# A change to a kernel

A Trainium2 kernel in Tile for eight cores. Each change is traced through the code before it is run; then its result is given, and at the end why.

## The inputs

From the reference program:

~~~python
kernel_name = 'mk_seq_postln_d2_jaxref_r4_c0d7a4'
~~~

The reference program's inputs, by name, type and shape, before any split over the cores:

~~~text
L0_attn_x: bfloat16 [4, 1024, 256]
L0_attn_Wq: bfloat16 [256, 256]
L0_attn_Wk: bfloat16 [256, 256]
L0_attn_Wv: bfloat16 [256, 256]
L0_attn_Wo: bfloat16 [256, 256]
L0_attn_Wg: bfloat16 [16, 256]
L0_attn_bg: bfloat16 [16]
L0_ffn_router_DE: bfloat16 [256, 8]
L0_ffn_w_in_shared_FD: bfloat16 [512, 256]
L0_ffn_w_out_shared_DF: bfloat16 [256, 512]
L0_ffn_w_swiglu_FD: bfloat16 [512, 256]
L0_ffn_w_in_eDF: bfloat16 [8, 256, 512]
L0_ffn_w_swiglu_eDF: bfloat16 [8, 256, 512]
L0_ffn_w_out_eFD: bfloat16 [8, 512, 256]
L1_attn_Wk: bfloat16 [256, 256]
L1_attn_bk: bfloat16 [256]
L1_attn_Wq: bfloat16 [256, 256]
L1_attn_bq: bfloat16 [256]
L1_attn_Wv: bfloat16 [256, 256]
L1_attn_bv: bfloat16 [256]
L1_attn_Wlr: bfloat16 [256, 1]
L1_attn_blr: bfloat16 [1]
L1_attn_W1: bfloat16 [256, 256]
L1_attn_b1: bfloat16 [256]
L1_attn_W2: bfloat16 [256, 256]
L1_attn_b2: bfloat16 [256]
L1_ffn_W1: bfloat16 [1024, 256]
L1_ffn_b1: bfloat16 [1024]
L1_ffn_W2: bfloat16 [256, 1024]
L1_ffn_b2: bfloat16 [256]
~~~

## The kernel

This version passes the check below. Parts that the changes do not touch are left out, as marked.

~~~python
import numpy as np
import ml_dtypes
import concourse.bass as bass
from concourse import mybir
BF = mybir.dt.bfloat16
F32 = mybir.dt.float32
AF = mybir.ActivationFunctionType
OP = mybir.AluOpType
AX = mybir.AxisListType
P = 128
def input_shard_spec():
    return {"L0_attn_x": (("core_a", "core_b"), None, None)}
def _consts():
    r = np.arange(P)
    ident = np.eye(P)
# ... lines 16 to 18 left out
    ones = np.ones((P, P))
# ... lines 20 to 23 left out
    same = (r[:, None] // 64 == r[None, :] // 64) * 1.0
# ... lines 25 to 28 left out
def kernel(tc, ins, outs):
    nc = tc.nc
    G = [list(range(8))]
    V, S, T, PL = nc.vector, nc.scalar, nc.tensor, nc.gpsimd
# ... lines 33 to 35 left out
    with ExitStack() as es:
        cp = es.enter_context(tc.sbuf_pool(name="cst", bufs=1))
        sb = es.enter_context(tc.sbuf_pool(name="sb", bufs=1))
        wk = es.enter_context(tc.sbuf_pool(name="wk", bufs=2))
# ... lines 40 to 43 left out
        s1p = ses.enter_context(tc.sbuf_pool(name="s1p", bufs=1))
        s1w = ses.enter_context(tc.sbuf_pool(name="s1w", bufs=2))
        pps = {t: es.enter_context(tc.tile_pool(name="ps" + t, bufs=n, space=bass.MemoryType.PSUM))
               for t, n in (("a", 3), ("b", 3), ("y", 2))}
        def psa(shape, dt=F32, tag="a"):
            return pps[tag].tile(shape, dt, tag=tag, name="ps_" + tag)
        def t_(name, shape, dt=BF, pool=None, tag=None):
            return (pool or sb).tile(shape, dt, name=name, tag=tag or name)
# ... lines 52 to 56 left out
        cc = ces.enter_context(tc.collective(replica_groups=G, shared_outs=[g2r[:], g1r[:], w2n[:], w1n[:]], sems=4))
# ... lines 58 to 64 left out
        def ldw(name, key, eng, pool=None):
            w = ins[key]
            n, d = w.shape
            tl = t_(name, [P, n // P, d], pool=pool)
            eng.dma_start(out=tl[:], in_=w[:, :].rearrange("(o p) d -> p o d", p=P))
            return tl
        def bcast_row(name, key, n, eng, dt=BF):
            tl = t_(name, [P, n], dt)
            src = ins[key]
            eng.dma_start(out=tl[:], in_=src[:].unsqueeze(0).broadcast_to([P, n]))
            return tl
        def col(name, key, n, eng):
            tl = t_(name, [P, n // P])
            eng.dma_start(out=tl[:], in_=ins[key][:].rearrange("(o p) -> p o", p=P))
            return tl
        xp = t_("xp", [P, 4, 256], pool=s1p)
        xo = t_("xo", [P, 4, 256], pool=s1p)
        nc.scalar.dma_start(out=cst[:], in_=cst_d[:, :])
        wg_n = t_("wg_n", [16, 256], pool=s1p)
        nc.gpsimd.dma_start(out=wg_n[:], in_=ins["L0_attn_Wg"][:, :])
        bg_b = bcast_row("bg_b", "L0_attn_bg", 16, nc.gpsimd)
        nc.sync.dma_start(out=xo[:], in_=x_in[0, bass.ds(half * 512, 512), :].rearrange("(t p) d -> p t d", p=P))
        wk_n = ldw("wk_n", "L0_attn_Wk", nc.scalar, s1p)
        wv_n = ldw("wv_n", "L0_attn_Wv", nc.scalar, s1p)
        wq_n = ldw("wq_n", "L0_attn_Wq", nc.sync, s1p)
        nc.scalar.preload_act_table_set("natural_log_exp_and_others")
        nc.sync.dma_start(out=xp[:], in_=x_in[0, 0:512, :].rearrange("(t p) d -> p t d", p=P))
        wo_n = ldw("wo_n", "L0_attn_Wo", nc.sync, s1p)
        rt = t_("rt", [P, 2, 8])
        nc.sync.dma_start(out=rt[:], in_=ins["L0_ffn_router_DE"][:, :].rearrange("(k p) e -> p k e", p=P))
        nc.sync.dma_start(out=flag[:], in_=flag_d[bass.ds(half, 1), :].rearrange("a p -> p a"))
        ident = cst[:, 0:P]
# ... lines 97 to 99 left out
        ones = cst[:, 4 * P:5 * P]
# ... lines 101 to 107 left out
        wsi_n = ldw("wsi_n", "L0_ffn_w_in_shared_FD", nc.sync, m2)
        wss_n = ldw("wss_n", "L0_ffn_w_swiglu_FD", nc.sync, m2)
        wso_n = ldw("wso_n", "L0_ffn_w_out_shared_DF", nc.sync, m2)
# ... lines 111 to 113 left out
        for e in range(8):
            nc.sync.dma_start(out=win[:, e], in_=ins["L0_ffn_w_in_eDF"][e].rearrange("(k p) f -> p k f", p=P))
            nc.sync.dma_start(out=wsw[:, e], in_=ins["L0_ffn_w_swiglu_eDF"][e].rearrange("(k p) f -> p k f", p=P))
            nc.sync.dma_start(out=wou[:, e], in_=ins["L0_ffn_w_out_eFD"][e].rearrange("(k p) d -> p k d", p=P))
        lwk = ldw("lwk", "L1_attn_Wk", nc.sync)
        lwv = t_("lwv", [P, 2, 257])
        nc.sync.dma_start(out=lwv[:, :, 0:256], in_=ins["L1_attn_Wv"][:, :].rearrange("(k p) d -> p k d", p=P))
        nc.sync.dma_start(out=lwv[:, :, 256:257], in_=ins["L1_attn_Wlr"][:, :].rearrange("(k p) d -> p k d", p=P))
        lw1 = ldw("lw1", "L1_attn_W1", nc.sync)
        lw2 = ldw("lw2", "L1_attn_W2", nc.sync)
        lwq = ldw("lwq", "L1_attn_Wq", nc.sync)
        bk_c = col("bk_c", "L1_attn_bk", 256, nc.gpsimd)
# ... lines 126 to 138 stand in the diff
        nc.sync.dma_start(out=lw1s[:], in_=ins["L1_attn_W1"][bass.ds(r0, 128), bass.ds(c0, 64)])
        nc.sync.dma_start(out=lw2s[:], in_=ins["L1_attn_W2"][bass.ds(r0, 128), bass.ds(c0, 64)])
        def transpose_w(dst, src, no, nk, evac, tag="a", scale=None):
            per = 8
            jobs = [(k, o) for k in range(nk) for o in range(no)]
            dflat = dst.rearrange("p k c -> p (k c)")
            for i in range(0, len(jobs), per):
                grp = jobs[i:i + per]
                ps = psa([P, 8 * P], BF, tag)
                for j, (k, o) in enumerate(grp):
                    T.transpose(ps[:, j * P:(j + 1) * P], src[:, o, k * P:(k + 1) * P], ident)
                n = len(grp) * P
                b = i * P
                evac(dflat[:, b:b + n], ps[:, 0:n])
        def ev_v(o, i):
            V.tensor_copy(o, i)
        def ev_s(o, i):
            S.copy(o, i)
        def phi2(dst, ps):
            n = ps.shape[-1]
            tmp = s1w.tile([P, n], BF, name="phA", tag="phA")
            rl = s1w.tile([P, n], BF, name="phB", tag="phB")
            S.activation(tmp[:], ps, AF.Exp)
            S.activation(rl[:], ps, AF.Relu)
            V.scalar_tensor_tensor(dst, tmp[:], 1.0, rl[:], OP.min, OP.add)
        def phi(dst, ps):
            n = ps.shape[-1]
            tmp = s1w.tile([P, n], BF, name="phA", tag="phA")
            S.activation(tmp[:], ps, AF.Exp)
            V.tensor_scalar(tmp[:], tmp[:], 1.0, None, OP.min)
            V.scalar_tensor_tensor(dst, ps, 1.0, tmp[:], OP.add, OP.max)
        mhalf = t_("mhalf", [P, 4], F32, pool=cp)
        PL.memset(mhalf[:], -0.5)
        def ln_stats(src, mv, rs):
            st = wk.tile([P, 6], F32, name="ln_st", tag="ln_st")
            V.bn_stats(st[:], src)
            V.bn_aggr(mv, st[:])
            V.tensor_scalar(rs, mv[:, 1:2], 1e-5, None, OP.add)
            PL.tensor_tensor(rs, rs, mhalf[:, 0:1], OP.pow)
        def layernorm(src, dst):
            mv = wk.tile([P, 2], F32, name="ln_mv", tag="ln_mv")
            rs = wk.tile([P, 1], F32, name="ln_rs", tag="ln_rs")
            ln_stats(src, mv[:], rs[:])
            V.tensor_scalar(dst, src, mv[:, 0:1], rs[:], OP.subtract, OP.mult)
        xr = t_("xr", [P, 2, 272], pool=s1p)
        V.memset(xr[:], 0.0)
        veo = [t_("veo%d" % c, [P, 2, 2, 288], pool=s1p) for c in range(4)]
        for c in range(4):
            V.memset(veo[c][:], 0.0)
        wkT = t_("wkT", [P, 2, 256], pool=s1p)
        wvT = t_("wvT", [P, 2, 256], pool=s1p)
# ... lines 190 to 195 left out
        ps = psa([P, 2, 16], BF)
# ... lines 197 to 224 left out
        ps = psa([P, 512], BF)
# ... lines 226 to 240 left out
        transpose_w(wvT[:], wv_n[:], 2, 2, ev_s)
        def par(ap):
            return ap.rearrange("p a c -> p (a c)")[:, 0:2 * 304 - 32].rearrange("p c -> p c")
        def vview(c, hl):
            f = veo[c][:, hl].rearrange("p a c -> p (a c)")
            o = []
            for b in range(2):
                s = f[:, b * 288:b * 288 + 256].rearrange("p (g x) -> p g x", x=32)
                o.append(s[:, :, b * 16:b * 16 + 16])
            return o
        for c in range(4):
# ... lines 252 to 254 left out
            pv = ps[:].rearrange("p (g x) -> p g x", x=32)
            hi, lo = vview(c, 0), vview(c, 1)
            for b in range(2):
                S.copy(hi[b], pv[:, :, b * 16:b * 16 + 16])
            for b in range(2):
                V.tensor_sub(lo[b], pv[:, :, b * 16:b * 16 + 16], hi[b])
        eqT = t_("eqT", [P, 2, 512], pool=s1p)
        qdT = t_("qdT", [P, 2, 512], pool=s1p)
        lgE = t_("lgE", [P, 64, 16], pool=s1p)
        S.copy(lgE[:], lgb[:, 4:8, :].rearrange("p a b -> p (a b)").unsqueeze(2).broadcast_to([P, 64, 16]))
# ... lines 265 to 271 left out
        for k in range(2):
            PL.tensor_copy(xr[:, k, k * P:(k + 1) * P], ident)
            PL.tensor_copy(xr[:, k, 256:264], rt[:, k, :])
        ps = psa([P, 4, 128], BF)
        for k in range(2):
            for o in range(2):
                T.transpose(ps[:, 2 * k + o, :], wo_n[:, o, k * P:(k + 1) * P], ident)
        S.copy(woT[:, :, 0:256], ps[:].rearrange("p (k o) c -> p k (o c)", k=2))
        ps = psa([P, 3, 8])
        for k in range(2):
            for o in range(2):
                T.matmul(ps[:, k, :], lhsT=wo_n[:, o, k * P:(k + 1) * P], rhs=rt[:, o, :], start=(o == 0), stop=(o == 1))
        for o in range(2):
            T.matmul(ps[:, 2, :], lhsT=ones, rhs=rt[:, o, :], start=(o == 0), stop=(o == 1))
        csr = t_("csr", [P, 8], F32)
        S.copy(csr[:], ps[:, 2, :])
        S.copy(woT[:, :, 256:264], ps[:, 0:2, :])
        V.tensor_sub(woT[:, :, 264:272], ps[:, 0:2, :], woT[:, :, 256:264])
        x1 = t_("x1", [P, 4, 256])
        x1T = t_("x1T", [P, 2, 512], pool=m2)
# ... lines 292 to 297 stand in the diff
        def gather(base, c, tp=None):
            oh = m2w.tile([P, 8, 64], BF, name="oh%d" % c, tag="oh%d" % c)
            ohg = m2w.tile([P, 8, 64], BF, name="ohg", tag="ohg")
            V.tensor_tensor(oh[:], iota[:, base:base + 64].unsqueeze(1).broadcast_to([P, 8, 64]),
                            r1[:, c, :].unsqueeze(2).broadcast_to([P, 8, 64]), OP.is_equal)
            V.tensor_mul(ohg[:], oh[:], gtb[:, c, :].unsqueeze(2).broadcast_to([P, 8, 64]))
            for a in range(2):
                ps = psa([P, 8, 64])
                T.matmul(ps[:], lhsT=x1[:, c, a * P:(a + 1) * P], rhs=ohg[:], start=True, stop=True)
                S.copy(xg[:, a, :, c, :], ps[:])
# ... lines 308 to 318 left out
        def ph_e(c):
            V.scalar_tensor_tensor(tm[:, c, :], csr[:], mv1[:, c, 0:1], scr[:, c, 8:16], OP.mult, OP.subtract)
            V.tensor_sub(sc[:, c, :], scr[:, c, 0:8], tm[:, c, :])
            V.max(m8[:, c, :], sc[:, c, :])
            V.tensor_scalar(msk[:, c, :], sc[:, c, :], m8[:, c, 1:2], None, OP.is_ge)
            ps = psa([P, 8])
            T.matmul(ps[:], lhsT=trs, rhs=msk[:, c, :], start=True, stop=True)
            V.tensor_scalar(nrs[:, c:c + 1], rs1[:, c:c + 1], -1.0, None, OP.mult)
            S.activation(gt[:, c, :], sc[:, c, :], AF.Exp, scale=nrs[:, c:c + 1])
            V.tensor_scalar(gt[:, c, :], gt[:, c, :], 1.0, None, OP.add)
            V.reciprocal(gt[:, c, :], gt[:, c, :])
            V.tensor_copy(gtb[:, c, :], gt[:, c, :])
            V.scalar_tensor_tensor(r1[:, c, :], ps[:], 1.0, msk[:, c, :], OP.add, OP.mult)
            gather(0, c)
        Dms, Phs, yhs = {}, {}, {}
        late = []
        def ph_a(c):
            B = Bs[c]
            Dm = s1w.tile([P, 16, 64], F32, name="Dm", tag="Dm")
            for j in range(2):
                ps = psa([P, 8, 64])
                T.matmul(ps[:], lhsT=aftb, rhs=B[:, 8 * j:8 * j + 8, :], start=True, stop=False)
                T.matmul(ps[:], lhsT=ident, rhs=n64.unsqueeze(1).broadcast_to([P, 8, 64]), start=False, stop=True)
                S.activation(Dm[:, 8 * j:8 * j + 8, :], ps[:], AF.Exp)
            Dms[c] = Dm
        def ph_b(c):
            Dm = Dms[c]
            Dv = Dm[:].rearrange("s (a r b) t -> s r a b t", a=2, r=4)
            tk = slice(c * P, (c + 1) * P)
# ... lines 348 to 358 left out
            for g in range(2):
                gs = slice(8 * g, 8 * g + 8)
# ... lines 361 to 380 left out
        def ph_d(c):
            yhl = yhs[c]
            tk = slice(c * P, (c + 1) * P)
            ps = psa([P, 272], tag="y")
            for k in range(2):
                T.matmul(ps[:], lhsT=xoT[:, k, tk], rhs=xr[:, k, :], start=(k == 0), stop=False)
# ... lines 387 to 390 left out
            late.append(V.tensor_copy(scr[:, c, :], ps[:, 256:272]))
            V.tensor_scalar(x1[:, c, :], ps[:, 0:256], mv1[:, c, 0:1], rs1[:, c:c + 1], OP.subtract, OP.mult)
            ps = psa([P, 2, 128], BF)
            for a in range(2):
                T.transpose(ps[:, a, :], x1[:, c, a * P:(a + 1) * P], ident)
            S.copy(x1T[:, :, tk], ps[:])
# ... lines 397 to 401 left out
        transpose_w(xpT[:], xp[:], 4, 2, ev_s)
        gates(xpT, 0)
        vall = t_("vall", [P, 4, 256], pool=s1p)
        for t in range(0, 4, 2):
# ... lines 406 to 409 left out
            S.copy(vall[:, t:t + 2, :], ps[:])
        ps = psa([P, 8, 16])
        for c in range(4):
            T.matmul(ps[:, c, :], lhsT=aft, rhs=lgb[:, c, :], start=True, stop=(c == 3))
            for d in range(c + 1, 4):
                T.matmul(ps[:, c, :], lhsT=ones, rhs=lgb[:, d, :], start=False, stop=(d == 3))
        T.matmul(ps[:, 4:8, :], lhsT=aftb, rhs=lgb[:, 4:8, :], start=True, stop=True)
        eS = t_("eS", [P, 8, 16], pool=s1p)
        S.activation(eS[:], ps[:], AF.Exp)
        kd = t_("kd", [P, 8, 16, 16], pool=s1p)
        for t in range(0, 8, 2):
            ps = psa([P, 2, 256])
            for u in range(2):
                xT = xpT if t < 4 else xoT
                c = ((t + u) % 4) * P
                for k in range(2):
                    T.matmul(ps[:, u, :], lhsT=xT[:, k, c:c + P], rhs=wkT[:, k, :], start=(k == 0), stop=(k == 1))
            ka = s1w.tile([P, 512], BF, name="ka", tag="ka")
            phi2(ka[:], ps[:].rearrange("p a b -> p (a b)"))
            eng = PL if t < 4 else V
            eng.tensor_tensor(kd[:, t:t + 2].rearrange("p a b c -> p (a b) c"),
# ... lines 431 to 443 stand in the diff
            c, j = i // 2, 64 * (i % 2)
            ps = psa([P, 2, 128])
            for h in range(2):
# ... lines 447 to 452 stand in the diff
        run("a2 b1")
        wsiT = t_("wsiT", [P, 2, 512], pool=m2)
        wssT = t_("wssT", [P, 2, 512], pool=m2)
        wsoT = t_("wsoT", [P, 4, 256], pool=m2)
# ... lines 457 to 462 stand in the diff
        V.tensor_reduce(cmax[:], ps[:], AX.X, OP.max)
        V.tensor_copy(cmxi[:], cmax[:])
        ses.close()
        m2b = mes.enter_context(tc.sbuf_pool(name="m2b", bufs=1, reuse_waits="tile"))
        m2c = mes.enter_context(tc.sbuf_pool(name="m2c", bufs=2, reuse_waits="tile"))
        oe = t_("oe", [P, 8, 2, 256], pool=m2b)
        ovf = t_("ovf", [P, 4, 256], pool=m2b)
        PL.memset(ovf[:], 0.0)
        def transp(c):
            q0 = 64 * (c % 2)
            ps = psa([P, 8, 128], BF)
# ... lines 474 to 479 stand in the diff
            if xe is None:
                xe = xg[:, :, e].rearrange("p k a b -> p k (a b)")
            hT = m2c.tile([P, 4, 256], BF, name="hT", tag="hT")
            for fh in range(2):
                p1 = psa([P, 2, 256])
                p2 = psa([P, 2, 256], tag="b")
                for f in range(2):
                    ff = (2 * fh + f) * P
                    for k in range(2):
# ... lines 489 to 499 stand in the diff
            ps = psa([P, 2, 256], tag="y")
            for j in range(2):
                for f in range(4):
                    T.matmul(ps[:, j, :], lhsT=hT[:, f, j * P:(j + 1) * P], rhs=wo_[:, f, :], start=(f == 0), stop=(f == 3))
            S.copy(oe[:, e] if dst is None else dst, ps[:])
        def scatter(ps, c, first, last):
            q0 = 64 * (c % 2)
            for e in range(8):
                T.matmul(ps[:], lhsT=ohT[q0:q0 + 64, c // 2, e, :], rhs=oe[q0:q0 + 64, e, c // 2, :],
                         start=(first and e == 0), stop=(last and e == 7))
        hs = t_("hs", [P, 4, 512], pool=m2)
        for f in range(4):
            p1 = psa([P, 512])
            for k in range(2):
                T.matmul(p1[:], lhsT=wsiT[:, k, f * P:(f + 1) * P], rhs=x1T[:, k, :], start=(k == 0), stop=(k == 1))
            p2 = psa([P, 512], tag="b")
            for k in range(2):
                T.matmul(p2[:], lhsT=wssT[:, k, f * P:(f + 1) * P], rhs=x1T[:, k, :], start=(k == 0), stop=(k == 1))
# ... lines 518 to 523 stand in the diff
            if prev is not None:
                expert_out(e - 1, prev)
# ... lines 526 to 532 stand in the diff
            V.memset(ovs[:], 0.0)
            with tc.For_i(0, 8, 1) as e:
                ee = bass.ds(e, 1)
                xo_e = t_("xo_e", [P, 2, 4, 64], pool=m2b)
                oT_e = t_("oT_e", [P, 2, 128], pool=m2b)
                oo_e = t_("oo_e", [P, 2, 256], pool=m2b)
                wa = t_("wa", [P, 2, 512], pool=m2b)
                wb = t_("wb", [P, 2, 512], pool=m2b)
                wc = t_("wc", [P, 4, 256], pool=m2b)
                V.tensor_copy(wa[:], win[:, ee, :, :].rearrange("p a k f -> p (a k) f"))
                V.tensor_copy(wb[:], wsw[:, ee, :, :].rearrange("p a k f -> p (a k) f"))
                V.tensor_copy(wc[:], wou[:, ee, :, :].rearrange("p a k f -> p (a k) f"))
                for c in range(4):
                    q0 = 64 * (c % 2)
                    oh = m2c.tile([P, 64], BF, name="ohf", tag="ohf")
                    ohg = m2c.tile([P, 64], BF, name="ohfg", tag="ohfg")
                    V.tensor_tensor(oh[:], iota[:, 64:128], r1[:, c, ee].broadcast_to([P, 64]), OP.is_equal)
                    V.tensor_tensor(ohg[:], oh[:], gtb[:, c, ee].broadcast_to([P, 64]), OP.mult)
                    for a in range(2):
                        ps = psa([P, 64])
                        T.matmul(ps[:], lhsT=x1[:, c, a * P:(a + 1) * P], rhs=ohg[:], start=True, stop=True)
                        S.copy(xo_e[:, a, c, :], ps[:])
                    ps = psa([P, 128], BF)
                    T.transpose(ps[q0:q0 + 64, :], oh[:], ident)
                    V.tensor_copy(oT_e[q0:q0 + 64, c // 2], ps[q0:q0 + 64])
                hT = expert(0, xo_e[:].rearrange("p k a b -> p k (a b)"), wa, wb)
                expert_out(0, hT, oo_e[:], wc)
                for c in range(4):
                    q0 = 64 * (c % 2)
                    ps = psa([P, 256], tag="b")
# ... lines 563 to 696 stand in the diff
            V.scalar_tensor_tensor(a[:], g[:], -1.0, g[:], OP.mult, OP.max)
            q = t_("gq" + name, [P, 66], F32)
# ... lines 699 to 708 stand in the diff
            V.scalar_tensor_tensor(bn[:], q[:, 64:66], -0.01, wp[:, 64:66], OP.mult, OP.add)
            inc = cc.remote_dma_broadcast_einops(wn[:], wm[:], remote_sem=sem, repeat="R p f -> S p R f")
            cc.wait_inc(sem, inc, acquire=[wn[:]])
            return bn
# ... lines 713 to 792 stand in the diff
~~~

## The check

Each version is built for the chip and then run in the instruction-level simulator with its race detector on. The run must end, and the outputs must be finite and agree with the reference within bounds. A version can fail by a data race, a semaphore race, a deadlock, NaN or inf, wrong values, a read of memory that it has not written, or a refusal by the build. The simulator fills memory that was never written with NaN and refuses most reads of bytes that still belong to an earlier tile. Tile gives a tile its slot at its first write; tiles of one tag take their slots in the order in which the code first writes them, while other ready work may be reordered; a deadlock over slots is found when the kernel is built.

## Change 1, to the kernel above

~~~diff
--- before.py
+++ after.py
@@ -126,13 +126,12 @@
         b1_c = col("b1_c", "L1_attn_b1", 256, nc.gpsimd)
         b2_c = col("b2_c", "L1_attn_b2", 256, nc.gpsimd)
         bq_c = col("bq_c", "L1_attn_bq", 256, nc.gpsimd)
-        bk_b = bcast_row("bk_b", "L1_attn_bk", 256, nc.gpsimd)
-        bv_b = bcast_row("bv_b", "L1_attn_bv", 256, nc.gpsimd)
-        b1_b = bcast_row("b1_b", "L1_attn_b1", 256, nc.gpsimd)
-        b2_b = bcast_row("b2_b", "L1_attn_b2", 256, nc.gpsimd)
+        bv_c = col("bv_c", "L1_attn_bv", 256, nc.gpsimd)
         blr_b = bcast_row("blr_b", "L1_attn_blr", 1, nc.gpsimd)
         fb1_c = col("fb1_c", "L1_ffn_b1", 1024, nc.gpsimd)
         fb2_b = bcast_row("fb2_b", "L1_ffn_b2", 256, nc.gpsimd)
+        f1_n = ldw("f1_n", "L1_ffn_W1", nc.sync)
+        f2_n = ldw("f2_n", "L1_ffn_W2", nc.sync)
         lw1s = t_("lw1s", [P, 64])
         lw2s = t_("lw2s", [P, 64])
         r0, c0 = (pid // 4) * 128, (pid % 4) * 64
@@ -292,6 +291,9 @@
         mv1 = t_("mv1", [P, 4, 2], F32)
         rs1 = t_("rs1", [P, 4], F32)
         scr = t_("scr", [P, 4, 16], F32)
+        lw2T = t_("lw2T", [P, 2, 256])
+        bkf, bvf, fb1f = t_("bkf", [P, 2], F32), t_("bvf", [P, 2], F32), t_("fb1f", [P, 8], F32)
+        wlrB = t_("wlrB", [P, 2, P])
         xg = t_("xg", [P, 2, 8, 4, 64], pool=m2)
         ohT = t_("ohT", [P, 2, 8, 128], pool=m2)
         ohs = {}
@@ -431,13 +433,14 @@
                               ka[:].rearrange("p (b c) -> p b c", c=16),
                               eS[:, t:t + 2, :].rearrange("p a b -> p (a b)").unsqueeze(2).broadcast_to([P, 32, 16]), OP.mult)
         kdf = kd[:].rearrange("p a b c -> p a (b c)")
-        st = [t_("st%d" % i, [P, 2, 128], F32, pool=s1p) for i in range(8)]
+        st = []
         stm = [t_("stm%d" % i, [P, 2, 128], pool=s1p) for i in range(8)]
         bd2 = bdm.unsqueeze(1).broadcast_to([P, 2, 128])
         ps = psa([P, 2, 128])
         for h in range(2):
             for c in range(4):
                 T.matmul(ps[:, h, :], lhsT=kdf[:, c, h * P:(h + 1) * P], rhs=vall[:, c, h * P:(h + 1) * P], start=(c == 0), stop=(c == 3))
+        st.append(s1w.tile([P, 2, 128], F32, name="st", tag="st"))
         S.mul(st[0][:], ps[:], flag[:])
         PL.tensor_tensor(stm[0][:], st[0][:], bd2, OP.mult)
         for i in range(7):
@@ -447,6 +450,7 @@
                 for b in range(2):
                     T.matmul(ps[:, h, :], lhsT=kdf[j:j + 64, 4 + c, h * P:(h + 1) * P], rhs=veo[c][j:j + 64, 0, b, h * P:(h + 1) * P],
                              start=(b == 0), stop=(b == 1))
+            st.append(s1w.tile([P, 2, 128], F32, name="st", tag="st"))
             for h in range(2):
                 V.scalar_tensor_tensor(st[i + 1][:, h, :], st[i][:, h, :], eqT[:, h, i * 64 + 63:i * 64 + 64], ps[:, h, :], OP.mult, OP.add)
             PL.tensor_tensor(stm[i + 1][:], st[i + 1][:], bd2, OP.mult)
@@ -457,6 +461,8 @@
         transpose_w(wsiT[:], wsi_n[:], 4, 2, ev_s)
         transpose_w(wssT[:], wss_n[:], 4, 2, ev_s)
         transpose_w(wsoT[:], wso_n[:], 2, 4, ev_s)
+        transpose_w(lw2T[:], lw2[:], 2, 2, ev_s)
+        PL.tensor_copy(wlrB[:], lwv[:, :, 256:257].broadcast_to([P, 2, P]))
         run("c0 a3 b2 d0 c1 e0 b3 d1 c2 e1 d2 c3 e2 d3 e3")
         ps = psa([P, 32])
         T.matmul(ps[:], lhsT=ones, rhs=msk[:].rearrange("p a b -> p (a b)"), start=True, stop=True)
@@ -474,6 +480,7 @@
             for e in range(8):
                 T.transpose(ps[q0:q0 + 64, e, :], ohs[c][:, e, :], ident)
             V.tensor_copy(ohT[q0:q0 + 64, c // 2], ps[q0:q0 + 64])
+        last = {}
         def expert(e, xe=None, wi=None, ws_=None):
             wi = win[:, e] if wi is None else wi
             ws_ = wsw[:, e] if ws_ is None else ws_
@@ -489,11 +496,11 @@
                         T.matmul(p1[:, f, :], lhsT=wi[:, k, ff:ff + P], rhs=xe[:, k],
                                  start=(k == 0), stop=(k == 1))
                     for k in range(2):
-                        T.matmul(p2[:, f, :], lhsT=ws_[:, k, ff:ff + P], rhs=xe[:, k],
+                        last["pe"] = T.matmul(p2[:, f, :], lhsT=ws_[:, k, ff:ff + P], rhs=xe[:, k],
                                  start=(k == 0), stop=(k == 1))
                 sl = m2c.tile([P, 2, 256], BF, name="sl2", tag="sl2")
                 S.activation(sl[:], p1[:], AF.Silu)
-                V.tensor_mul(hT[:, 2 * fh:2 * fh + 2, :], sl[:], p2[:])
+                last["dve"] = V.tensor_mul(hT[:, 2 * fh:2 * fh + 2, :], sl[:], p2[:])
             return hT
         def expert_out(e, hT, dst=None, wo_=None):
             wo_ = wou[:, e] if wo_ is None else wo_
@@ -518,6 +525,47 @@
             sl = wk.tile([P, 512], BF, name="sl", tag="sl")
             S.activation(sl[:], p1[:], AF.Silu)
             V.tensor_mul(hs[:, f, :], sl[:], p2[:])
+        with tc.issue_after(late[-1].ins):
+            V.tensor_copy(bkf[:], bk_c[:])
+            V.tensor_copy(bvf[:], bv_c[:])
+            V.tensor_copy(fb1f[:], fb1_c[:])
+        onf = t_("onf", [P, P], F32)
+        PL.memset(onf[:], 1.0)
+        tsum = t_("tsum", [P, 2, 2], F32)
+        thr = t_("thr", [P, 2, 2], F32)
+        flats = [w[:].rearrange("p a b -> p (a b)") for w in (f1_n, f2_n)]
+        def tern_sum(w, g):
+            V.tensor_reduce(tsum[:, w, g:g + 1], flats[w][:, 1024 * g:1024 * g + 1024], AX.X, OP.add, apply_absolute_value=True)
+        def tern_thr(w):
+            ps = psa([P, 2], tag="y")
+            T.matmul(ps[:], lhsT=onf[:], rhs=tsum[:, w, :], start=True, stop=True)
+            V.tensor_reduce(thr[:, w, 0:1], ps[:], AX.X, OP.add)
+            V.tensor_scalar(thr[:, w, 0:1], thr[:, w, 0:1], 0.5 / 262144.0, 0.5e-5, OP.mult, OP.add)
+            V.tensor_scalar(thr[:, w, 1:2], thr[:, w, 0:1], -1.0, None, OP.mult)
+        def tern_q(w, g):
+            fl = flats[w][:, 1024 * g:1024 * g + 1024]
+            ta = m2c.tile([P, 1024], BF, name="tern_a", tag="tern_a")
+            tb = m2c.tile([P, 1024], BF, name="tern_b", tag="tern_b")
+            V.tensor_scalar(ta[:], fl, thr[:, w, 0:1], -1.0, OP.is_gt, OP.add)
+            V.tensor_scalar(tb[:], fl, thr[:, w, 1:2], None, OP.is_ge)
+            V.tensor_add(fl, ta[:], tb[:])
+        def side(e):
+            if e == 0:
+                tern_sum(0, 0)
+                tern_sum(0, 1)
+            elif e == 1:
+                tern_thr(0)
+                tern_q(0, 0)
+            elif e == 2:
+                tern_q(0, 1)
+            elif e == 3:
+                tern_sum(1, 0)
+                tern_sum(1, 1)
+            elif e == 4:
+                tern_thr(1)
+                tern_q(1, 0)
+            elif e == 5:
+                tern_q(1, 1)
         prev = None
         for e in range(8):
             hT = expert(e)
@@ -526,7 +574,15 @@
             prev = hT
             if 2 <= e < 6:
                 transp(e - 2)
-        expert_out(7, prev)
+            with tc.issue_after(last["dve"].ins):
+                side(e)
+        with tc.issue_after(last["pe"].ins):
+            expert_out(7, prev)
+            pss = [psa([P, 256], tag=t) for t in ("b", "b", "a", "y")]
+            for c in range(4):
+                T.matmul(pss[c][:], lhsT=ident, rhs=x1[:, c, :], start=True, stop=False)
+                for f in range(4):
+                    T.matmul(pss[c][:], lhsT=hs[:, f, c * P:(c + 1) * P], rhs=wsoT[:, f, :], start=False, stop=False)
         ovr = nc.values_load(cmxi[0:1, 0:1], min_val=0, max_val=128)
         with tc.If(ovr > 64):
             ovs = t_("ovs", [P, 4, 256], F32, pool=m2b)
@@ -563,134 +619,132 @@
                     T.matmul(ps[:], lhsT=oT_e[q0:q0 + 64, c // 2, :], rhs=oo_e[q0:q0 + 64, c // 2, :], start=True, stop=True)
                     V.tensor_add(ovs[:, c, :], ovs[:, c, :], ps[:])
             V.tensor_copy(ovf[:], ovs[:])
+        def ln_pair(srcs, dsts):
+            st = wk.tile([P, 2, 6], F32, name="lp_st", tag="lp_st")
+            mv = wk.tile([P, 2, 2], F32, name="lp_mv", tag="lp_mv")
+            rs = wk.tile([P, 2], F32, name="lp_rs", tag="lp_rs")
+            for u in range(2):
+                V.bn_stats(st[:, u, :], srcs[u])
+                V.bn_aggr(mv[:, u, :], st[:, u, :])
+            V.tensor_scalar(rs[:].unsqueeze(2), mv[:, :, 1:2], 1e-5, None, OP.add)
+            PL.tensor_tensor(rs[:], rs[:], mhalf[:, 0:2], OP.pow)
+            for u in range(2):
+                V.tensor_scalar(dsts[u], srcs[u], mv[:, u, 0:1], rs[:, u:u + 1], OP.subtract, OP.mult)
+        def flip_pair(dst, src, g):
+            ps = psa([P, 2, 256], BF)
+            for a in range(2):
+                for u in range(2):
+                    T.transpose(ps[:, a, u * P:(u + 1) * P], src[:, 2 * g + u, a * P:(a + 1) * P], ident)
+            S.copy(dst[:, :, 256 * g:256 * g + 256], ps[:])
         x2 = t_("x2", [P, 4, 256])
         x2T = t_("x2T", [P, 2, 512])
         for c in range(4):
-            ps = psa([P, 256], tag="b")
-            T.matmul(ps[:], lhsT=ident, rhs=x1[:, c, :], start=True, stop=False)
-            T.matmul(ps[:], lhsT=ident, rhs=ovf[:, c, :], start=False, stop=False)
-            for f in range(4):
-                T.matmul(ps[:], lhsT=hs[:, f, c * P:(c + 1) * P], rhs=wsoT[:, f, :], start=False, stop=False)
-            scatter(ps, c, False, True)
-            layernorm(ps[:], x2[:, c, :])
-            ps = psa([P, 2, 128], BF)
-            for a in range(2):
-                T.transpose(ps[:, a, :], x2[:, c, a * P:(a + 1) * P], ident)
-            S.copy(x2T[:, :, c * P:(c + 1) * P], ps[:])
+            T.matmul(pss[c][:], lhsT=ident, rhs=ovf[:, c, :], start=False, stop=False)
+        for g in range(2):
+            for e in range(8):
+                for c in (2 * g, 2 * g + 1):
+                    q0 = 64 * (c % 2)
+                    T.matmul(pss[c][:], lhsT=ohT[q0:q0 + 64, c // 2, e, :], rhs=oe[q0:q0 + 64, e, c // 2, :], start=False, stop=(e == 7))
+        for g in range(2):
+            ln_pair([pss[2 * g][:], pss[2 * g + 1][:]], [x2[:, 2 * g, :], x2[:, 2 * g + 1, :]])
+            flip_pair(x2T, x2, g)
         mes.close()
         lt = es.enter_context(tc.sbuf_pool(name="lt", bufs=1, reuse_waits="tile"))
-        f1_n = ldw("f1_n", "L1_ffn_W1", nc.sync, lt)
-        f2_n = ldw("f2_n", "L1_ffn_W2", nc.sync, lt)
-        lw2T = t_("lw2T", [P, 2, 256], pool=lt)
-        transpose_w(lw2T[:], lw2[:], 2, 2, ev_s)
-        h0T = t_("h0T", [P, 2, 512], pool=lt)
-        qmT = t_("qmT", [P, 2, 512], pool=lt)
-        h1T = t_("h1T", [P, 2, 512], pool=lt)
-        for h in range(2):
-            ps = psa([P, 512])
-            for k in range(2):
-                T.matmul(ps[:], lhsT=lwk[:, k, h * P:(h + 1) * P], rhs=x2T[:, k, :], start=(k == 0), stop=(k == 1))
-            S.activation(h0T[:, h, :], ps[:], AF.Identity, bias=bk_c[:, h:h + 1])
-        for h in range(2):
-            ps = psa([P, 512])
-            for k in range(2):
-                T.matmul(ps[:], lhsT=lw1[:, k, h * P:(h + 1) * P], rhs=h0T[:, k, :], start=(k == 0), stop=(k == 1))
-            sl = wk.tile([P, 512], BF, name="sl", tag="sl")
-            S.activation(sl[:], ps[:], AF.Silu, bias=b1_c[:, h:h + 1])
-            V.tensor_add(h1T[:, h, :], h0T[:, h, :], sl[:])
-        h0 = t_("h0", [P, 4, 256], pool=lt)
-        vm = t_("vm", [P, 4, 256], F32, pool=lt)
-        z1 = t_("z1", [P, 4, 256], F32, pool=lt)
-        z2 = t_("z2", [P, 4, 256], F32, pool=lt)
-        h1 = t_("h1", [P, 4, 256], pool=lt)
-        aw = t_("aw", [P, 4], F32)
+        def tl(name, dt=BF, shape=(P, 2, 512)):
+            return t_(name, list(shape), dt, pool=lt)
+        h0T, h1T, qmT, hvT, s2T, weT = tl("h0T"), tl("h1T"), tl("qmT"), tl("hvT"), tl("s2T"), tl("weT")
+        d2T, d1T, dz2T, dz1T, dhT = tl("d2T"), tl("d1T"), tl("dz2T"), tl("dz1T"), tl("dhT")
+        awb = tl("awb", BF, (P, 512))
         hbl = t_("hbl", [P, 1], F32)
         with tc.issue_after(late[-1].ins):
             V.tensor_scalar(hbl[:], blr_b[:], 0.5, None, OP.mult)
-        def b2(t):
-            return t[:].unsqueeze(1).broadcast_to([P, 2, 256])
-        for c in range(0, 4, 2):
-            ps = psa([P, 2, 256])
-            for u in range(2):
-                for k in range(2):
-                    T.matmul(ps[:, u, :], lhsT=h1T[:, k, (c + u) * P:(c + u + 1) * P], rhs=lw2[:, k, :], start=(k == 0), stop=(k == 1))
-            V.tensor_tensor(z2[:, c:c + 2, :], ps[:], b2(b2_b), OP.add)
-        for c in range(0, 4, 2):
-            ps = psa([P, 2, 256])
-            for u in range(2):
-                for k in range(2):
-                    T.matmul(ps[:, u, :], lhsT=x2T[:, k, (c + u) * P:(c + u + 1) * P], rhs=lwk[:, k, :], start=(k == 0), stop=(k == 1))
-            V.tensor_tensor(h0[:, c:c + 2, :], ps[:], b2(bk_b), OP.add)
-        for c in range(4):
-            ps = psa([P, 257])
+        def proj(ps, w, src, h):
             for k in range(2):
-                T.matmul(ps[:], lhsT=x2T[:, k, c * P:(c + 1) * P], rhs=lwv[:, k, :], start=(k == 0), stop=(k == 1))
-            V.tensor_tensor(vm[:, c, :], ps[:, 0:256], bv_b[:], OP.add)
-            S.activation(aw[:, c:c + 1], ps[:, 256:257], AF.Tanh, scale=0.5, bias=hbl[:])
-        V.tensor_scalar(aw[:], aw[:], 1.0, 0.5 * 0.1 * 2.0 / 256.0, OP.add, OP.mult)
-        for c in range(0, 4, 2):
-            ps = psa([P, 2, 256])
-            for u in range(2):
-                for k in range(2):
-                    T.matmul(ps[:, u, :], lhsT=h0T[:, k, (c + u) * P:(c + u + 1) * P], rhs=lw1[:, k, :], start=(k == 0), stop=(k == 1))
-            V.tensor_tensor(z1[:, c:c + 2, :], ps[:], b2(b1_b), OP.add)
-        ps = psa([P, 4, 256], BF)
-        for c in range(4):
-            for a in range(2):
-                T.transpose(ps[:, c, a * P:(a + 1) * P], h1T[:, a, c * P:(c + 1) * P], ident)
-        V.tensor_copy(h1[:], ps[:])
-        hv = t_("hv", [P, 4, 256], pool=lt)
-        V.tensor_sub(hv[:], h1[:], vm[:])
-        s2 = t_("s2", [P, 4, 256], pool=lt)
-        d2 = t_("d2", [P, 4, 256], pool=lt)
-        d1 = t_("d1", [P, 4, 256], pool=lt)
-        S.activation(s2[:], z2[:], AF.Silu)
-        S.activation(d2[:], z2[:], AF.Derivative_silu)
-        S.activation(d1[:], z1[:], AF.Derivative_silu)
-        V.tensor_add(hv[:], hv[:], s2[:])
-        we = t_("we", [P, 4, 256], pool=lt)
-        dz2 = t_("dz2", [P, 4, 256], pool=lt)
-        dz1 = t_("dz1", [P, 4, 256], pool=lt)
-        for c in range(4):
-            V.tensor_scalar(we[:, c, :], hv[:, c, :], aw[:, c:c + 1], None, OP.mult)
-        V.tensor_mul(dz2[:], we[:], d2[:])
+                T.matmul(ps, lhsT=w[:, k, h * P:(h + 1) * P], rhs=src[:, k, :], start=(k == 0), stop=(k == 1))
+        pz1 = [psa([P, 512], tag="y") for h in range(2)]
+        for h in range(2):
+            ps = psa([P, 512])
+            proj(ps[:], lwk, x2T, h)
+            if h == 0:
+                S.activation(h0T[:, h, :], ps[:], AF.Identity, bias=bk_c[:, h:h + 1])
+            else:
+                V.tensor_scalar(h0T[:, h, :], ps[:], bkf[:, h:h + 1], None, OP.add)
+        for h in range(2):
+            proj(pz1[h][:], lw1, h0T, h)
+            sl = wk.tile([P, 512], BF, name="sl", tag="sl")
+            S.activation(sl[:], pz1[h][:], AF.Silu, bias=b1_c[:, h:h + 1])
+            V.tensor_add(h1T[:, h, :], h0T[:, h, :], sl[:])
+        pv = [psa([P, 512]) for h in range(2)]
+        for h in range(2):
+            proj(pv[h][:], lwv, x2T, h)
+        pl = psa([P, 512])
+        for k in range(2):
+            T.matmul(pl[:], lhsT=wlrB[:, k, :], rhs=x2T[:, k, :], start=(k == 0), stop=(k == 1))
+        pz2 = [psa([P, 512], tag="b") for h in range(2)]
+        for h in range(2):
+            proj(pz2[h][:], lw2, h1T, h)
+            V.scalar_tensor_tensor(hvT[:, h, :], pv[h][:], bvf[:, h:h + 1], h1T[:, h, :], OP.add, OP.subtract)
+            S.activation(s2T[:, h, :], pz2[h][:], AF.Silu, bias=b2_c[:, h:h + 1])
+        S.activation(awb[:], pl[:], AF.Tanh, scale=0.5, bias=hbl[:])
+        V.tensor_scalar(awb[:], awb[:], 1.0, 0.5 * 0.1 * 2.0 / 256.0, OP.add, OP.mult)
+        for h in range(2):
+            S.activation(d2T[:, h, :], pz2[h][:], AF.Derivative_silu, bias=b2_c[:, h:h + 1])
+        for h in range(2):
+            S.activation(d1T[:, h, :], pz1[h][:], AF.Derivative_silu, bias=b1_c[:, h:h + 1])
+        nc.scalar.preload_act_table_set("silu_and_others")
+        for h in range(2):
+            V.tensor_sub(s2T[:, h, :], s2T[:, h, :], hvT[:, h, :])
+            V.tensor_mul(weT[:, h, :], s2T[:, h, :], awb[:])
+            V.tensor_mul(dz2T[:, h, :], weT[:, h, :], d2T[:, h, :])
+        def nat(src, dst, evs):
+            for g in range(2):
+                ps = psa([P, 2, 256], BF)
+                for u in range(2):
+                    for a in range(2):
+                        T.transpose(ps[:, u, a * P:(a + 1) * P], src[:, a, (2 * g + u) * P:(2 * g + u + 1) * P], ident)
+                evs[g](dst[:, 2 * g:2 * g + 2, :], ps[:])
+        h0, h1, dz2, dz1 = [t_(n, [P, 4, 256], pool=lt) for n in ("h0", "h1", "dz2", "dz1")]
+        nat(h1T, h1, (ev_s, ev_s))
+        nat(h0T, h0, (ev_s, ev_s))
+        for h in range(2):
+            ps = psa([P, 512], tag="b")
+            proj(ps[:], lw2T, dz2T, h)
+            V.tensor_add(dhT[:, h, :], ps[:], weT[:, h, :])
+            V.tensor_mul(dz1T[:, h, :], dhT[:, h, :], d1T[:, h, :])
+        nat(dz2T, dz2, (ev_s, ev_s))
         def grads(hh, dz, gs, recv_t, sem):
-            ps = psa([P, 2, 256])
+            ps = psa([P, 2, 256], tag="b")
             for a in range(2):
                 for c in range(4):
                     T.matmul(ps[:, a, :], lhsT=hh[:, c, a * P:(a + 1) * P], rhs=dz[:, c, :], start=(c == 0), stop=(c == 3))
-            pb = psa([P, 2])
+            pb = psa([P, 2], tag="b")
             for a in range(2):
                 for c in range(4):
-                    T.matmul(pb[:, a:a + 1], lhsT=dz[:, c, a * P:(a + 1) * P], rhs=ones[:, 0:1], start=(c == 0), stop=(c == 3))
+                    last["g"] = T.matmul(pb[:, a:a + 1], lhsT=dz[:, c, a * P:(a + 1) * P], rhs=ones[:, 0:1], start=(c == 0), stop=(c == 3))
+            S.copy(gs[:, 0:4, 0:64], ps[:, 0, :].rearrange("p (b f) -> p b f", f=64))
+            V.tensor_copy(gs[:, 4:8, 0:64], ps[:, 1, :].rearrange("p (b f) -> p b f", f=64))
             V.tensor_copy(gs[:, :, 64:66], pb[:].unsqueeze(1).broadcast_to([P, 8, 2]))
-            S.copy(gs[:, :, 0:64], ps[:].rearrange("p a (b f) -> p (a b) f", f=64))
             inc = cc.remote_dma_broadcast_einops(recv_t[:], gs[:], remote_sem=sem, rearrange="R p S f -> S p R f")
             cc.wait_inc(sem, inc, acquire=[recv_t[:]])
         g2s = t_("g2s", [P, 8, 66], pool=lt)
         g1s = t_("g1s", [P, 8, 66], pool=lt)
-        dz2T = t_("dz2T", [P, 2, 512], pool=lt)
-        ps = psa([P, 2, 512], BF)
-        for a in range(2):
-            for c in range(4):
-                T.transpose(ps[:, a, c * P:(c + 1) * P], dz2[:, c, a * P:(a + 1) * P], ident)
-        V.tensor_copy(dz2T[:], ps[:])
-        for c in range(0, 4, 2):
-            ps = psa([P, 2, 256])
-            for u in range(2):
-                for k in range(2):
-                    T.matmul(ps[:, u, :], lhsT=dz2T[:, k, (c + u) * P:(c + u + 1) * P], rhs=lw2T[:, k, :], start=(k == 0), stop=(k == 1))
-            dh = wk.tile([P, 2, 256], BF, name="dh", tag="dh")
-            V.tensor_add(dh[:], ps[:], we[:, c:c + 2, :])
-            V.tensor_mul(dz1[:, c:c + 2, :], dh[:], d1[:, c:c + 2, :])
         grads(h1, dz2, g2s, g2r, cc.sems[0])
+        nat(dz1T, dz1, (ev_s, ev_v))
         grads(h0, dz1, g1s, g1r, cc.sems[1])
-        for h in range(2):
-            ps = psa([P, 512])
-            for k in range(2):
-                T.matmul(ps[:], lhsT=lwq[:, k, h * P:(h + 1) * P], rhs=x2T[:, k, :], start=(k == 0), stop=(k == 1))
-            S.activation(qmT[:, h, :], ps[:], AF.Identity, bias=bq_c[:, h:h + 1])
+        f1T = t_("f1T", [P, 2, 1024], pool=lt)
+        f2T = t_("f2T", [P, 8, 256], pool=lt)
+        with tc.issue_after(last["g"].ins):
+            for h in range(2):
+                ps = psa([P, 512])
+                proj(ps[:], lwq, x2T, h)
+                S.activation(qmT[:, h, :], ps[:], AF.Identity, bias=bq_c[:, h:h + 1])
+            transpose_w(f1T[:], f1_n[:], 8, 2, ev_s)
+            transpose_w(f2T[:], f2_n[:], 2, 8, ev_s)
         def update(name, gr, ws, bc, wn, sem):
+            wp = t_("wp" + name, [P, 66], F32)
+            with tc.issue_after(late[-1].ins):
+                V.tensor_scalar(wp[:, 0:64], ws[:], 1.0 - 1e-4, None, OP.mult)
+                V.tensor_scalar(wp[:, 64:66], bc[:], 1.0 - 1e-4, None, OP.mult)
             g = t_("g" + name, [P, 66], F32)
             V.tensor_reduce(g[:], gr[:].rearrange("p r f -> p f r"), AX.X, OP.add)
             a = t_("ga" + name, [P, 66], F32)
@@ -699,10 +753,6 @@
             V.tensor_scalar(a[:], a[:], 1e-8, None, OP.add)
             V.reciprocal(a[:], a[:])
             V.tensor_mul(q[:], g[:], a[:])
-            wp = t_("wp" + name, [P, 66], F32)
-            with tc.issue_after(late[-1].ins):
-                V.tensor_scalar(wp[:, 0:64], ws[:], 1.0 - 1e-4, None, OP.mult)
-                V.tensor_scalar(wp[:, 64:66], bc[:], 1.0 - 1e-4, None, OP.mult)
             wm = t_("wm" + name, [P, 64])
             V.scalar_tensor_tensor(wm[:], q[:, 0:64], -0.01, wp[:, 0:64], OP.mult, OP.add)
             bn = t_("bn" + name, [P, 2], F32)
@@ -713,80 +763,73 @@
         b2n = update("2", g2r, lw2s, b2_c, w2n, cc.sems[2])
         b1n = update("1", g1r, lw1s, b1_c, w1n, cc.sems[3])
         ces.close()
-        fin = [t_("fin%d" % t, [P, 8, 256], pool=lt) for t in range(4)]
-        cc = es.enter_context(tc.collective(replica_groups=G, shared_outs=[f[:] for f in fin], sems=4))
-        f1T = t_("f1T", [P, 2, 1024], pool=lt)
-        f2T = t_("f2T", [P, 8, 256], pool=lt)
-        def ternary(name, wn_):
-            flat = wn_[:].rearrange("p a b -> p (a b)")
-            s = t_("ts" + name, [P, 1], F32)
-            V.tensor_reduce(s[:], flat, AX.X, OP.add, apply_absolute_value=True)
-            onf = t_("onf", [P, P], F32, pool=lt)
-            V.memset(onf[:], 1.0)
-            ps = psa([P, 1])
-            T.matmul(ps[:], lhsT=onf[:], rhs=s[:], start=True, stop=True)
-            th = t_("th" + name, [P, 1], F32)
-            nth = t_("nth" + name, [P, 1], F32)
-            V.tensor_scalar(th[:], ps[:], 0.5 / 262144.0, 0.5e-5, OP.mult, OP.add)
-            V.tensor_scalar(nth[:], th[:], -1.0, None, OP.mult)
-            a = t_("tern_a", [P, 2048], pool=lt)
-            b = t_("tern_b", [P, 2048], pool=lt)
-            V.tensor_scalar(a[:], flat, th[:], -1.0, OP.is_gt, OP.add)
-            V.tensor_scalar(b[:], flat, nth[:], None, OP.is_ge)
-            V.tensor_add(flat, a[:], b[:])
-        ternary("1", f1_n)
-        ternary("2", f2_n)
-        transpose_w(f1T[:], f1_n[:], 8, 2, ev_s)
-        transpose_w(f2T[:], f2_n[:], 2, 8, ev_s)
+        fin = [t_("fin%d" % t, [P, 8, 512], pool=lt) for t in range(2)]
+        cc = es.enter_context(tc.collective(replica_groups=G, shared_outs=[f[:] for f in fin], sems=2))
         w1v = w1n[:].rearrange("p (a b) f -> p a (b f)", a=2)
         w2v = w2n[:].rearrange("p (a b) f -> p a (b f)", a=2)
+        bhl = t_("bhl", [P, 2, 2])
+        V.tensor_copy(bhl[:, :, 0], b2n[:])
+        V.tensor_sub(bhl[:, :, 1], b2n[:], bhl[:, :, 0])
+        ps = psa([2, 256], tag="y")
+        for h in range(2):
+            T.matmul(ps[:, h * P:(h + 1) * P], lhsT=bhl[:, h, :], rhs=ident, start=True, stop=True)
+        brow = t_("brow", [2, 256])
+        S.copy(brow[:], ps[:])
         hT = t_("rhT", [P, 2, 512], pool=lt)
-        rT = t_("rrT", [P, 2, 512], pool=lt)
         for h in range(2):
             ps = psa([P, 512])
-            for k in range(2):
-                T.matmul(ps[:], lhsT=w1v[:, k, h * P:(h + 1) * P], rhs=qmT[:, k, :], start=(k == 0), stop=(k == 1))
+            proj(ps[:], w1v, qmT, h)
             sl = wk.tile([P, 512], BF, name="sl", tag="sl")
             S.activation(sl[:], ps[:], AF.Silu, bias=b1n[:, h:h + 1])
             V.tensor_add(hT[:, h, :], qmT[:, h, :], sl[:])
-        for h in range(2):
-            ps = psa([P, 512])
-            for k in range(2):
-                T.matmul(ps[:], lhsT=w2v[:, k, h * P:(h + 1) * P], rhs=hT[:, k, :], start=(k == 0), stop=(k == 1))
-            sl = wk.tile([P, 512], BF, name="sl", tag="sl")
-            S.activation(sl[:], ps[:], AF.Silu, bias=b2n[:, h:h + 1])
-            V.tensor_add(rT[:, h, :], hT[:, h, :], sl[:])
         x3 = t_("x3", [P, 4, 256], pool=lt)
         x3T = t_("x3T", [P, 2, 512], pool=lt)
-        for c in range(4):
-            ps = psa([P, 256], BF)
-            for a in range(2):
-                T.transpose(ps[:, a * P:(a + 1) * P], rT[:, a, c * P:(c + 1) * P], ident)
-            xs = wk.tile([P, 256], F32, name="xs", tag="xs")
-            V.tensor_add(xs[:], ps[:], x2[:, c, :])
-            layernorm(xs[:], x3[:, c, :])
-            ps = psa([P, 2, 128], BF)
-            for a in range(2):
-                T.transpose(ps[:, a, :], x3[:, c, a * P:(a + 1) * P], ident)
-            S.copy(x3T[:, :, c * P:(c + 1) * P], ps[:])
+        xs = t_("xs4", [P, 4, 256], F32, pool=lt)
+        rsl = t_("rsl", [P, 4, 256], pool=lt)
+        def retr(g):
+            pz = psa([P, 2, 256])
+            ph = psa([P, 2, 256], tag="b")
+            for u in range(2):
+                c = 2 * g + u
+                tk = slice(c * P, (c + 1) * P)
+                for k in range(2):
+                    T.matmul(pz[:, u, :], lhsT=hT[:, k, tk], rhs=w2v[:, k, :], start=(k == 0), stop=False)
+                T.matmul(pz[:, u, :], lhsT=ones[0:2, :], rhs=brow[:], start=False, stop=True)
+            for u in range(2):
+                c = 2 * g + u
+                tk = slice(c * P, (c + 1) * P)
+                T.matmul(ph[:, u, :], lhsT=ident, rhs=x2[:, c, :], start=True, stop=False)
+                for a in range(2):
+                    T.matmul(ph[:, u, a * P:(a + 1) * P], lhsT=hT[:, a, tk], rhs=ident, start=False, stop=(a == 1))
+            S.activation(rsl[:, 2 * g:2 * g + 2, :], pz[:], AF.Silu)
+            V.tensor_add(xs[:, 2 * g:2 * g + 2, :], ph[:], rsl[:, 2 * g:2 * g + 2, :])
+            ln_pair([xs[:, 2 * g, :], xs[:, 2 * g + 1, :]], [x3[:, 2 * g, :], x3[:, 2 * g + 1, :]])
+            flip_pair(x3T, x3, g)
+        retr(0)
+        retr(1)
         fh = t_("fh", [P, 8, 512], pool=lt)
-        for f in range(8):
-            ps = psa([P, 512])
-            for k in range(2):
-                T.matmul(ps[:], lhsT=f1T[:, k, f * P:(f + 1) * P], rhs=x3T[:, k, :], start=(k == 0), stop=(k == 1))
-            S.activation(fh[:, f, :], ps[:], AF.Relu, bias=fb1_c[:, f:f + 1])
-        ov = out[:, :, :].rearrange("b s d -> (b s) d").rearrange("(r t p) d -> t p r d", r=8, t=4)
-        xb = t_("xb", [P, 4, 256], F32, pool=lt)
-        V.tensor_tensor(xb[:], x3[:], fb2_b[:].unsqueeze(1).broadcast_to([P, 4, 256]), OP.add)
-        for c in range(4):
-            ps = psa([P, 256])
-            for f in range(8):
-                T.matmul(ps[:], lhsT=fh[:, f, c * P:(c + 1) * P], rhs=f2T[:, f, :], start=(f == 0), stop=(f == 7))
-            xs = wk.tile([P, 256], F32, name="xs", tag="xs")
-            V.tensor_add(xs[:], ps[:], xb[:, c, :])
-            o = wk.tile([P, 256], BF, name="fo", tag="fo")
-            layernorm(xs[:], o[:])
-            sem = cc.sems[c]
-            inc = cc.remote_dma_broadcast_einops(fin[c][:], o[:], remote_sem=sem, repeat="R p f -> S p R f")
-            cc.wait_inc(sem, inc, acquire=[fin[c][:]])
-            nc.sync.dma_start(out=ov[c], in_=fin[c][:])
+        ov = out[:, :, :].rearrange("b s d -> (b s) d").rearrange("(r g u p) d -> g p r u d", r=8, g=2, u=2)
+        for g in range(2):
+            tk = slice(256 * g, 256 * g + 256)
+            for f in range(0, 8, 2):
+                ps = psa([P, 2, 256])
+                for j in range(2):
+                    for k in range(2):
+                        T.matmul(ps[:, j, :], lhsT=f1T[:, k, (f + j) * P:(f + j + 1) * P], rhs=x3T[:, k, tk], start=(k == 0), stop=(k == 1))
+                S.activation(fh[:, f, tk], ps[:, 0, :], AF.Relu, bias=fb1_c[:, f:f + 1])
+                V.tensor_scalar(fh[:, f + 1, tk], ps[:, 1, :], fb1f[:, f + 1:f + 2], 0.0, OP.add, OP.max)
+            po = []
+            for u in range(2):
+                c = 2 * g + u
+                ps = psa([P, 256], tag="b")
+                T.matmul(ps[:], lhsT=ident, rhs=x3[:, c, :], start=True, stop=False)
+                T.matmul(ps[:], lhsT=ones[0:1, :], rhs=fb2_b[0:1, :], start=False, stop=False)
+                for f in range(8):
+                    T.matmul(ps[:], lhsT=fh[:, f, c * P:(c + 1) * P], rhs=f2T[:, f, :], start=False, stop=(f == 7))
+                po.append(ps)
+            o = wk.tile([P, 2, 256], BF, name="fo", tag="fo")
+            ln_pair([po[0][:], po[1][:]], [o[:, 0, :], o[:, 1, :]])
+            sem = cc.sems[g]
+            inc = cc.remote_dma_broadcast_einops(fin[g][:], o[:].rearrange("p u d -> p (u d)"), remote_sem=sem, repeat="R p f -> S p R f")
+            cc.wait_inc(sem, inc, acquire=[fin[g][:]])
+            nc.sync.dma_start(out=ov[g], in_=fin[g][:].rearrange("p r (u d) -> p r u d", u=2))
~~~

### Trace

1. Hunks in order.
 - Loads: `bk_b, bv_b, b1_b, b2_b` go, `bv_c` comes; `f1_n`, `f2_n` move from `lt` to `sb`.
 - New `sb` tiles `lw2T`, `bkf`, `bvf`, `fb1f`, `wlrB`.
 - `st`: eight `s1p` tiles become one `s1w` tag with two slots.
 - `transpose_w(lw2T…)` moves before `run("c0 …")`, and the new `wlrB` copy stands there too.
 - `last` records instructions; ternary work becomes `side(e)` among the experts, with `m2c` tags `tern_a`, `tern_b`.
 - `pss`: four PSUM tiles (b, b, a, y) opened before the `If` and finished after it; `ln_pair`, `flip_pair`.
 - The L1 attention gradient is recomputed feature-major; `grads` splits its evacuation.
 - `update` hoists `wp`; `fin` becomes two [P,8,512] tiles, with `sems=2`.
 - `bhl`/`brow`, `retr`, the FFN by halves, the output view `ov[g]`.

2. `st` rotation. `st[0]` is written by `S.mul`, in slot 0. Trip i=0 writes `st[1]` (slot 1) and reads `st[0]`. Trip i=1 writes `st[2]`, which needs slot 0: its readers are the two V instructions of i=0 and `PL.tensor_tensor(stm[0]…)`, none of which needs `st[2]`. Trip i=6 writes `st[7]` in slot 1 after `st[5]`'s readers, and reads `st[6]`. Two live tiles suffice. `stm[i]` keep separate names.

3. Space. Stage 1 per partition, `wk` aside: removed 8 × 1 KiB of `st` and 4 × 512 B of rows; added `f1_n` and `f2_n` 8 KiB, two `st` slots 2 KiB, `lw2T` 1 KiB, `wlrB` 512 B, `onf` 512 B, `brow` 512 B and small tiles. `wk` aside, growth is about 2.5 KiB. In the expert stage `m2c` gains 2 tags × 2 slots × 2 KiB = 8 KiB besides the `sb` growth. `fin` stays 16 KiB in all. The total cannot be formed, because pool contents are left out.

4. Ternary. `ldw` fills `f1_n` and `f2_n` long before. `tern_sum(0,0)` and `(0,1)` cover columns 0–1023 and 1024–2047. `tern_thr(0)` multiplies by the ones matrix and reduces both columns, so the threshold has the full sum, and `0.5 / 262144.0` stays right. Both sums come at e=0, before e=1 and e=2 overwrite the weights. For x above the threshold the two terms give 0+1; between, −1+1; below, −1+0. The transposes into `f1T` and `f2T` follow in code and depend on these writes.

5. Does `issue_after(last["dve"].ins)` tie a knot? Its edges hold only the same engine's instructions, behind a DVE multiply of the expert just traced. At e=4, `expert_out(3)` precedes `tern_thr(1)` in tag `y`; that matmul needs `tsum` from e=3. `expert(5)` needs the hT slot of expert 3, freed by `expert_out(3)`, already earlier. Every edge points backward. No cycle appears.

6. `pss` slots. Tags a, b and y have 3, 3 and 2 banks. After `pss`, one b, two a and one y remain. Inside the `If`, `expert` takes one a and one b per half, `expert_out` one y, and the scatter one b; each is evacuated without needing `pss`. In the skipped branch nothing is needed. Groups stay open across the block in banks no other live tile has, so no other `first_mm` can clear their bits.

7. `pss` contents. Each has ident·x1 with `start=True`, four `hs` products, ident·`ovf`, then eight scatter products, ending at e=7. `ovf` is zeroed by `PL.memset` and overwritten in the `If`; the read comes after. The loop alternates c=2g and 2g+1, rows 0–63 and 64–127. Do two row tiles meet in one bank? No: c=0 and 1 hold different banks, and the preceding K=128 matmuls use all row groups. The Trainium skill's PSUM page forbids only different row tiles in one bank at once.

8. `ln_pair`: `st[:, u, :]` is six wide, `mv[:, u, :]` two; `rs[:].unsqueeze(2)` is [P,2,1], like `mv[:, :, 1:2]`. `mhalf[:, 0:2]` exists in [P,4]. GpSimd reads SBUF only. `flip_pair` writes columns 256g to 256g+255 with u order matching.

9. PSUM in the gradient phase. `pz1` takes both y banks, waiting on `pss[3]`, whose last reader is `ln_pair` of g=1, before it. `pv` and `pl` take all three a banks after the two h0 tiles are evacuated. `pz2` takes two b. No `nat` is traced before `pv` and `pl` have their readers, so `nat` gets a bank. `pz1` is last read by `d1T`; no y is demanded until `brow`.

10. Gradient algebra. `hvT` = v + bv − h1 and `s2T` − `hvT` = s2 + h1 − v − bv, matching the old `h1 - vm + s2`. `wlrB` has 128 equal columns, so `pl` holds the rate in every partition, per token; `awb` multiplies by the same constant. `proj(ps, lw2T, dz2T, h)` contracts over W2's output feature, giving dz2·W2ᵀ transposed; adding `weT` matches the old `dh`. Both h of `dz2T` are written before. `lwv` is 257 wide, and `proj` reads columns 0–255 only.

11. Scalars: `bkf`, `bvf` and `fb1f` are F32 copies of loaded columns, written before use. `lw2T` and `wlrB` are written before `run`. `nat` transposes [feature, a, token] blocks into [token, feature]; two BF outputs fill 1 KiB of a bank.

12. `grads`: `ps[:, 0, :]` goes to blocks 0–3 by ScalarE and `ps[:, 1, :]` to 4–7 by VectorE. Do the two reads collide in the bank? Tile serialises two engines in one bank of a tensor. All 66 columns of `gs` are written before the send. Each `sems` index is still used once: 0 and 1 in `grads`, 2 and 3 in `update`.

13. `bhl` and `brow`. The high and low halves of `b2n` transpose to [2,128] per h, exactly. `ones[0:2]` times `brow` adds both rows, so `pz` gets the bias at near F32 precision. Groups in `pz` finish u=0 before u=1's `start=True`, which clears bits but not data.

14. `ph`: the identity of x2 opens 256 columns; the two hT transposes add on 128 columns each with bits set. The stop is named only on a=1; the skill states `last_mm` has no effect. The sum x2 + h + silu(z) matches the old `rT` + x2.

15. FFN. Columns `tk` of `fh` for both g cover 512 tokens; even f uses ScalarE, odd f uses add then max on VectorE. `po` for c=2g and 2g+1 reads only columns of that half. The K=1 matmul adds `fb2_b`'s row 0 to every token. `ident`·x3 replaces `xb`.

16. Output. `o` is [P,512] flattened and `fin[g]` is [P,8,512], with one semaphore per g. Token r·512 + g·256 + u·128 + p matches c = 2g+u. The store has four dimensions p, r, u, d, where r's step of 131072 elements does not merge with u's 32768 × 2. Does a DMA accept that? The Trainium skill states no limit on it, and the last dimension is contiguous. It remains a build question no printed line settles.

17. `preload_act_table_set("silu_and_others")` names a set the skill does not list; later functions are Silu, Relu, Identity and copies. This too is open only at build.

18. No failing order, value or slot was found. The riskiest access is `pss` held across the `If`; it is closed by the one b, two a and one y banks left free. What remains open is space, the four-dimensional store and the set name, so the forecast is a pass with a build refusal as the main alternative.

Verdict before the run: it passes the check (chance of passing: 72 in 100).

### Result

The version deadlocked.

~~~text
concourse.bass_interp.DeadlockException: Deadlock detected!
Tile ps_a_1952 (needed by I-1924, BassTileConditionalBlock from kernel.py::587) is waiting for a slot of tag 'a' of pool 'psa' (bufs=3); only 1 of that tag's slots is held (by ps_a_1888), but this control-flow block can't start until as many are free as its body uses.
If the tiles on a line above must be live at the same time, raise bufs= for their tag or give some of them another tag.
Core 0, ins I-2052, InstMatmult from kernel.py::642 deadlocked waiting for instruction I-2049, InstTensorCopy from kernel.py::621 to complete in instruction I-2052
Core 0, ins I-2053, InstMatmult from kernel.py::642 deadlocked waiting for instruction I-2049, InstTensorCopy from kernel.py::621 to complete in instruction I-2053
Core 0, ins I-2056, InstMatmult from kernel.py::647 deadlocked waiting for instruction I-2052, InstMatmult from kernel.py::642 to start in instruction I-2056
Core 0, ins I-2057, InstMatmult from kernel.py::647 deadlocked waiting for instruction I-2053, InstMatmult from kernel.py::642 to start in instruction I-2057
Core 0, ins I-2058, InstMatmult from kernel.py::647 deadlocked waiting for instruction I-2056, InstMatmult from kernel.py::647 to start in instruction I-2058
Core 0, ins I-2059, InstMatmult from kernel.py::647 deadlocked waiting for instruction I-2057, InstMatmult from kernel.py::647 to start in instruction I-2059
Core 0, ins I-2061, InstMatmult from kernel.py::647 deadlocked waiting for instruction I-2059, InstMatmu
~~~

## Why change 1 failed

Another version passed the same check. Against the failing version:

~~~diff
--- before.py
+++ after.py
@@ -481,7 +481,7 @@
                 T.transpose(ps[q0:q0 + 64, e, :], ohs[c][:, e, :], ident)
             V.tensor_copy(ohT[q0:q0 + 64, c // 2], ps[q0:q0 + 64])
         last = {}
-        def expert(e, xe=None, wi=None, ws_=None):
+        def expert(e, xe=None, wi=None, ws_=None, tag2="b"):
             wi = win[:, e] if wi is None else wi
             ws_ = wsw[:, e] if ws_ is None else ws_
             if xe is None:
@@ -489,7 +489,7 @@
             hT = m2c.tile([P, 4, 256], BF, name="hT", tag="hT")
             for fh in range(2):
                 p1 = psa([P, 2, 256])
-                p2 = psa([P, 2, 256], tag="b")
+                p2 = psa([P, 2, 256], tag=tag2)
                 for f in range(2):
                     ff = (2 * fh + f) * P
                     for k in range(2):
@@ -578,7 +578,7 @@
                 side(e)
         with tc.issue_after(last["pe"].ins):
             expert_out(7, prev)
-            pss = [psa([P, 256], tag=t) for t in ("b", "b", "a", "y")]
+            pss = [psa([P, 256], tag=t) for t in ("b", "b", "b", "y")]
             for c in range(4):
                 T.matmul(pss[c][:], lhsT=ident, rhs=x1[:, c, :], start=True, stop=False)
                 for f in range(4):
@@ -611,11 +611,11 @@
                     ps = psa([P, 128], BF)
                     T.transpose(ps[q0:q0 + 64, :], oh[:], ident)
                     V.tensor_copy(oT_e[q0:q0 + 64, c // 2], ps[q0:q0 + 64])
-                hT = expert(0, xo_e[:].rearrange("p k a b -> p k (a b)"), wa, wb)
+                hT = expert(0, xo_e[:].rearrange("p k a b -> p k (a b)"), wa, wb, "a")
                 expert_out(0, hT, oo_e[:], wc)
                 for c in range(4):
                     q0 = 64 * (c % 2)
-                    ps = psa([P, 256], tag="b")
+                    ps = psa([P, 256])
                     T.matmul(ps[:], lhsT=oT_e[q0:q0 + 64, c // 2, :], rhs=oo_e[q0:q0 + 64, c // 2, :], start=True, stop=True)
                     V.tensor_add(ovs[:, c, :], ovs[:, c, :], ps[:])
             V.tensor_copy(ovf[:], ovs[:])
@@ -832,4 +832,5 @@
             sem = cc.sems[g]
             inc = cc.remote_dma_broadcast_einops(fin[g][:], o[:].rearrange("p u d -> p (u d)"), remote_sem=sem, repeat="R p f -> S p R f")
             cc.wait_inc(sem, inc, acquire=[fin[g][:]])
-            nc.sync.dma_start(out=ov[g], in_=fin[g][:].rearrange("p r (u d) -> p r u d", u=2))
+            for u, eng in ((0, nc.sync), (1, nc.scalar)):
+                eng.dma_start(out=ov[g][:, :, u, :], in_=fin[g][:, :, u * 256:(u + 1) * 256])
~~~

The message states the rule: a control-flow block "can't start until as many are free as its body uses". The block is the `If` on `ovr`. For tag `a` one slot is held, by `ps_a_1888`; the only `a` tile that the printed code keeps open across the `If` is `pss[2]`, from `("b", "b", "a", "y")`. That tile stays live past the block: its group is finished by the `ovf` matmuls and the scatter, and `ln_pair` reads it last. Those matmuls wait for `V.tensor_copy(ovf[:], ovs[:])` inside the block, as the message shows for I-2052 and I-2049. So the block waits for the slot and the slot's release waits for the block.

Only two of three `a` slots were free and the block could not start, so the body is counted as using all three; the code writes `a` tiles inside it repeatedly. By the same count, `b` would likely also fail, though the message does not name it: two held, one free, while the body takes `b` in `expert` and again in the scatter loop.

The repair gives `pss` all three `b` slots and one `y`, and moves the body's `p2` to `a` through `tag2` and its scatter tile to `a` by dropping `tag="b"`. The body then needs no `b`, and `a` has nothing held across it. This removes the cycle. The body still uses one `y` with one of two held, which is evidently allowed, since that version passed.

On a chip. The build stops while the instructions are being ordered, so no program exists and nothing reaches a chip.

The trace in hindsight. Step 6 went wrong: "After `pss`, one b, two a and one y remain … each is evacuated without needing `pss`." It assumed the body takes slots one at a time, as straight-line code does, so that one free slot is enough. A conditional block is scheduled as a unit, and its slots must be free before it starts. The printed code shows the body writing `a` and `b` tiles many times (`psa([P, 64])`, `psa([P, 128], BF)`, `p1`, `p2`, the scatter tile) while `pss` holds one `a` and two `b`. It also shows that `pss` cannot be released before the block ends, because of `ovf`. In the kernel before the change the accumulators were opened after the `If`, so none was held across it. Step 6's remark "In the skipped branch nothing is needed" is also false for the builder, which reserves slots whichever way the branch goes. Step 18 rested its pass on this same count. Step 16's open store and step 17's set name were not what stopped the build; the passing version keeps the set name and splits the store.

To carry over. When a change keeps PSUM tiles live across a Tile `If` whose body does not use them, count per tag the slots held against those that the block's body uses (at most the tag's `bufs`), since, as the message puts it, the block can't start until as many are free as its body uses; then check whether the held tiles wait on the block's output.
